# A change to a kernel

A Trainium2 kernel in raw Bass for eight cores. Each change is traced through the code before it is run; then its result is given, and at the end why.

## The reference

~~~python
import numpy as np
import jax
import jax.numpy as jnp
def _softmax(x, axis=-1):
    return jax.nn.softmax(x, axis=axis)
def _gelu(x):
    return jax.nn.gelu(x, approximate=True)
def _silu(x):
    return jax.nn.silu(x)
def _sigmoid(x):
    return jax.nn.sigmoid(x)
def _layernorm(x, axis=-1, eps=1e-05):
    m = jnp.mean(x, axis=axis, keepdims=True)
    v = jnp.var(x, axis=axis, keepdims=True)
    return (x - m) / jnp.sqrt(v + eps)
def _scatter_add(tgt, idx, src, axis=0):
    return tgt.at[idx].add(src)
def _segment_sum(src, seg, n):
    return jax.ops.segment_sum(src, seg, n)
kernel_name = 'mk_adj_resnorm_d2_adj_r2_43e054'
def setup_inputs(seed: int=0):
    np.random.seed(seed)
    _w = jnp.asarray
    def _rec_inputs():
        import jax
        import jax.numpy as jnp
        _gk = jax.random.key(seed)
        x = -9.806e-05 + 1 * jax.random.normal(jax.random.fold_in(_gk, 1), (4096, 64), jnp.float32)
        _w = (1.0 + jnp.arange(4096, dtype=jnp.float32)) ** (-0.5)
        _w = _w / _w.mean()
        _pij = jnp.clip(0.00195312 * _w[:, None] * _w[None, :], 0.0, 1.0)
        _a = jax.random.uniform(jax.random.fold_in(_gk, 2), (4096, 4096)) < _pij
        adj = _a.astype(jnp.int32)
        return (x, adj)
    x, adj = _rec_inputs()
    def _L0_gnn_setup():
        import jax, jax.numpy as jnp
        import numpy as np
        ALPHA = 0.2
        NEG_BIG = -9000000000000000.0
        key = jax.random.key(seed)
        k1, k2, k3, k4, k5 = jax.random.split(key, 5)
        N, M, F_in, F_out = (4096, 4096, 64, 64)
        item_embs = jax.random.normal(k1, (N, F_in), dtype=jnp.float32)
        entity_embs = jax.random.normal(k2, (M, F_in), dtype=jnp.float32)
        adj = jax.random.randint(k3, (N, M), 0, 2, dtype=jnp.int32)
        W = jax.random.normal(k4, (F_in, F_out), dtype=jnp.float32)
        a = jax.random.normal(k5, (2 * F_out, 1), dtype=jnp.float32)
        return {'item_embs': item_embs, 'entity_embs': entity_embs, 'adj': adj, 'W': W, 'a': a}
    _L0_gnn_all = _L0_gnn_setup()
    _L0_gnn_in = {k: v for k, v in _L0_gnn_all.items() if k in ('entity_embs', 'W', 'a')}
    del _L0_gnn_all
    def _L1_gnn_setup():
        import jax, jax.numpy as jnp
        import numpy as np
        N = 4096
        F_IN = 64
        F_OUT = 64
        ALPHA = 0.2
        NEG_INF = -9000000000000000.0
        key = jax.random.key(seed)
        k1, k2, k3, k4 = jax.random.split(key, 4)
        h = jax.random.normal(k1, (N, F_IN), dtype=jnp.float32)
        adj = jax.random.randint(k2, (N, N), 0, 2, dtype=jnp.int32)
        W = jax.random.normal(k3, (F_OUT, F_IN), dtype=jnp.float32) * (1.0 / np.sqrt(F_IN))
        a = jax.random.normal(k4, (2 * F_OUT,), dtype=jnp.float32) * (1.0 / np.sqrt(2 * F_OUT))
        return {'h': h, 'adj': adj, 'W': W, 'a': a}
    _L1_gnn_all = _L1_gnn_setup()
    _L1_gnn_in = {k: v for k, v in _L1_gnn_all.items() if k in ('W', 'a')}
    del _L1_gnn_all
    return {'x': x, 'adj': adj, 'L0_gnn_entity_embs': _L0_gnn_in['entity_embs'], 'L0_gnn_W': _L0_gnn_in['W'], 'L0_gnn_a': _L0_gnn_in['a'], 'L1_gnn_W': _L1_gnn_in['W'], 'L1_gnn_a': _L1_gnn_in['a']}
def reference(x, adj, L0_gnn_entity_embs, L0_gnn_W, L0_gnn_a, L1_gnn_W, L1_gnn_a):
    import jax
    import jax.numpy as jnp
    def _L0_gnn_ref(item_embs, entity_embs, adj, W, a):
        import jax, jax.numpy as jnp
        import numpy as np
        ALPHA = 0.2
        NEG_BIG = -9000000000000000.0
        F_out = W.shape[1]
        Wh = item_embs @ W
        We = entity_embs @ W
        a1 = a[:F_out, 0]
        a2 = a[F_out:, 0]
        scores = (Wh @ a1)[:, None] + (We @ a2)[None, :]
        e = jnp.where(scores > 0, scores, ALPHA * scores)
        e = jnp.where(adj > 0, e, NEG_BIG)
        attention = jax.nn.softmax(e, axis=1)
        entity_emb_weighted = attention @ entity_embs
        h_prime = entity_emb_weighted + item_embs
        return jax.nn.elu(h_prime)
    def _L1_gnn_ref(h, adj, W, a):
        import jax, jax.numpy as jnp
        import numpy as np
        N = 4096
        F_IN = 64
        F_OUT = 64
        ALPHA = 0.2
        NEG_INF = -9000000000000000.0
        Wh = h @ W.T
        a1, a2 = (a[:F_OUT], a[F_OUT:])
        src = Wh @ a1
        dst = Wh @ a2
        e = jax.nn.leaky_relu(src[:, None] + dst[None, :], negative_slope=ALPHA)
        scores = jnp.where(adj > 0, e, NEG_INF)
        attention = jax.nn.softmax(scores, axis=1)
        h_prime = attention @ Wh
        return jax.nn.elu(h_prime)
    x = _layernorm(x + _L0_gnn_ref(x, L0_gnn_entity_embs, adj, L0_gnn_W, L0_gnn_a), axis=-1)
    x = _layernorm(x + _L1_gnn_ref(x, adj, L1_gnn_W, L1_gnn_a), axis=-1)
    return x
_drawn_inputs = setup_inputs
def setup_inputs(seed=0):
    import zlib
    import numpy as np
    out = dict(_drawn_inputs(seed))
    spreads = {}
    factors = {}
    for name, (base, spread) in spreads.items():
        noise = np.random.default_rng([zlib.crc32(name.encode()), seed]).standard_normal(out[name].shape)
        drawn = base * np.exp(spread * noise) if base else spread * noise
        out[name] = jnp.asarray(drawn.astype(out[name].dtype))
    for name, factor in factors.items():
        out[name] = (out[name] * factor).astype(out[name].dtype)
    return out
~~~

## The kernel

This version passes the check below. Parts that the changes do not touch are left out, as marked.

~~~python
from contextlib import ExitStack
import concourse.bass as bass
from concourse import mybir
ALU = mybir.AluOpType
ACT = mybir.ActivationFunctionType
AX = mybir.AxisListType
F32 = mybir.dt.float32
BF16 = mybir.dt.bfloat16
I32 = mybir.dt.int32
P = 128
CORES = 8
QUADS = 4
QUAD = P // QUADS
SLOPE = 0.2
EPS = 1e-5
# ... lines 16 to 21 stand in the diff
OWN_GROUP = 5
CHUNKS = 4
def two_attention_layers(nc, adj, entities, nodes, nodes_T, weights_of_layers, out):
    _, T, F = nodes.shape
    N = T * P
    B = out.shape[0]
    GT = B // P
    G = N // B
    CT = T // CHUNKS
    HALF = P // 2
# ... lines 32 to 38 stand in the diff
    PER = T // QUADS
    STEPS = (G + 1) * T
    FIRST, LAST = G, G + 1
    SPLIT = (OWN_GROUP + 1) * GT
    TILES = (range(T), range(SPLIT), range(SPLIT, T))
# ... lines 44 to 52 stand in the diff
    DEN_AT = 14
# ... lines 54 to 61 left out
    with ExitStack() as ctx:
        def sb(name, shape, dt):
            return ctx.enter_context(nc.sbuf_tensor(name, shape, dt))
        def bank(name, shape):
            return ctx.enter_context(nc.psum_tensor(name, shape, F32))
# ... lines 67 to 79 stand in the diff
        tmp_a = sb("tmp_a", [P, GT, F], F32)
        tmp_b = sb("tmp_b", [P, GT, F], F32)
        nodes_T_sb = sb("nodes_T_sb", [P, B], F32)
# ... lines 83 to 89 stand in the diff
        window_at = sb("window_at", [P, WINDOWS], F32)
# ... lines 91 to 100 left out
        d_col = sb("d_col", [P, 2, T], F32)
        nd8_col = sb("nd8_col", [P, 2, T], F32)
        s_col = sb("s_col", [P, T + GT], F32)
        s8_col = sb("s8_col", [P, GT], F32)
# ... lines 105 to 116 left out
        u_col = sb("u_col", [P, 3, GT], F32)
# ... lines 118 to 121 left out
        score = [bank(f"score{i}", [P, B]) for i in range(BANKS)]
        acc = [bank(f"acc{i}", [P, B]) for i in range(2)]
        rows = bank("rows", [P, B])
# ... lines 125 to 129 left out
        chunk_in = [[sem(f"chunk_in{s}_{c}") for c in range(CHUNKS)] for s in range(SLOTS)]
        nodes_T_in = [sem(f"nodes_T_in{i}") for i in range(2)]
        query_weights_done = sem("query_weights_done")
        query_weights_kept = sem("query_weights_kept")
# ... lines 134 to 139 stand in the diff
        reps_made = sem("reps_made")
# ... lines 141 to 143 left out
        cols0_made = sem("cols0_made")
        own_s_made = sem("own_s_made")
        d1_made = sem("d1_made")
# ... lines 147 to 155 left out
        sum_T_done = sem("sum_T_done")
# ... lines 157 to 163 stand in the diff
        guard_turned = sem("guard_turned")
        guard_read = sem("guard_read")
        u_made = sem("u_made")
        scored = sem("scored")
        filled = sem("filled")
        exped = sem("exped")
# ... lines 170 to 189 left out
        dve_step = sem("dve_step")
        block = ctx.enter_context(nc.Block())
        def layer_of(n):
            return n // G
        def guard_of(k):
            n, jt = divmod(k, T)
            return n if n < G or jt < SPLIT else LAST
        def first_step(m):
            return m * T if m < LAST else G * T + SPLIT if m == LAST else STEPS
        def part_of(m):
            return max(0, m - G + 1)
        def queries_at(n):
            return slice(n * GT, (n + 1) * GT)
        def edge_slot(n):
            return (n if n < G else OWN_GROUP) % SLOTS
        def edges_come(n):
            return 16 * ((n if n < G else OWN_GROUP) // SLOTS + 1)
        def u_at(m):
            return max(0, m - G + 1)
        def s_use(n):
# ... lines 210 to 218 stand in the diff
            return row.unsqueeze(1).to_broadcast([P, count, WINDOWS])
        def wide(column):
            return column.unsqueeze(2).to_broadcast([P, GT, F])
        def over(row, count):
            return row.unsqueeze(1).to_broadcast([P, count, F])
        def den_bank(m):
            return score[0] if m == LAST else acc[m % 2]
# ... lines 226 to 233 stand in the diff
            def load_nodes_T(g):
                h = g % 2 * HALF
                sp.dma_start(nodes_T_sb[h:h + HALF, :], nodes_T[g]).then_inc(nodes_T_in[g % 2], 16)
# ... lines 237 to 241 left out
            sp.wait_ge(chunk_in[0][CHUNKS - 2], 16)
            sp.dma_start(x[:, GT:T, :], nodes[:, GT:T, :]).then_inc(nodes_in, 16)
            for g in range(2, G):
                sp.wait_ge(rows_spread, s_use(g - 2) + 1)
# ... lines 246 to 251 left out
        def _(pool):
            steps = [0]
            def mine(ins):
                steps[0] += 1
                ins.then_inc(pool_step, 1)
                pool.wait_ge(pool_step, steps[0])
# ... lines 258 to 264 stand in the diff
            def add_values(layer):
                rows, count = values[layer], T // 2
                while count >= 1:
                    ins = pool.tensor_tensor(halves[:, 0:count, :], rows[:, 0:count, :],
                                             rows[:, count:2 * count, :], ALU.add)
                    if count == 1:
                        ins.then_inc(values_added, 1)
                    else:
                        mine(ins)
                    rows, count = halves, count // 2
            def bound_keys():
                hi, lo, width, scale = (span[:, 1, i:i + 1] for i in range(4))
# ... lines 277 to 279 left out
                while count > 1:
                    count //= 2
                    mine(pool.tensor_tensor(w_squares[:, 0:count], w_squares[:, 0:count],
# ... lines 283 to 288 stand in the diff
                pool.tensor_tensor(scale, scale, scale, ALU.mult).then_inc(span1_made, 1)
                pool.wait_ge(span1_made, 1)
            def row_sums(rows, to):
                width = F // 2
                while width > 1:
                    mine(pool.tensor_tensor(tmp_a[:, :, 0:width], rows[:, :, 0:width],
                                            rows[:, :, width:2 * width], ALU.add))
                    rows, width = tmp_a, width // 2
# ... lines 297 to 301 left out
            def finish(g):
# ... lines 303 to 323 left out
                mine(pool.tensor_scalar(stats[:, 3, :], stats[:, 2, :], 1.0 / F, EPS, ALU.mult,
                                        ALU.add))
                mine(pool.tensor_tensor(stats[:, 1, :], stats[:, 3, :], half_neg[:, :], ALU.pow))
                pool.tensor_tensor(to, to, wide(stats[:, 1, :]), ALU.mult).then_inc(normed, 1)
                pool.wait_ge(normed, g + 1)
# ... lines 329 to 336 stand in the diff
                    pool.wait_ge(weights_made, g + 1)
                mine(pool.tensor_tensor(z_new[:, :, :], window_columns(z, GT),
                                        per_window(window_at[:, :], GT), ALU.add))
                pool.tensor_scalar(z_new[:, :, :], z_new[:, :, :], TOP, None, ALU.min
                                   ).then_inc(z1_made, 1)
            def add_rest():
                rest, share = halves[:, 0:GT, :], stats[:, 0, :]
# ... lines 344 to 354 left out
            mine(pool.memset(ident[:, :], 0.0))
            mine(pool.affine_select(out=ident[:, :], in_=ident[:, :], compare_op=ALU.not_equal,
                                    fill=1.0, base=0, pattern=[[-1, P]], channel_multiplier=1))
# ... lines 358 to 364 stand in the diff
            pool.wait_ge(consts_made, 1)
# ... lines 366 to 385 left out
        def _(act):
# ... lines 387 to 395 left out
            def exp_step(k):
                act.wait_ge(filled, k + 1)
                if k >= PROBS:
# ... lines 399 to 415 stand in the diff
                    act.wait_ge(den_turned, m)
                nc.scalar.copy(acc_sb[:, 0, :, :], by_tile(acc[m % 2][:, :])).then_inc(acc_kept, 1)
                if m == LAST:
                    return
                act.wait_ge(counted, first_step(m + 1) // QUADS)
                nc.scalar.copy(acc_sb[:, 1, :, :], by_tile(sums[:, :])).then_inc(den_kept, 1)
            def keep_attended(m):
                act.wait_ge(turn_done, m + 1)
# ... lines 424 to 430 stand in the diff
                if m >= 1:
                    act.wait_ge(guard_turned, m)
                nc.scalar.copy(sums_sb[:, :, :], by_tile(guard_bank(m)[:, :])).then_inc(sums_kept, 1)
# ... lines 434 to 440 left out
            def keep_sum_T():
                act.wait_ge(sum_T_done, 1)
                nc.scalar.copy(sum_T[:, :], acc[LAST % 2][0:F, 0:P]).then_inc(sum_T_kept, 1)
            def keep_sum(layer):
                act.wait_ge(sum_done, layer + 1)
                nc.scalar.copy(value_sum[:, layer, :], acc[1][:, P:P + F]).then_inc(sum_kept, 1)
# ... lines 447 to 450 left out
            for k in range(STEPS):
# ... lines 452 to 464 left out
                if n == G:
# ... lines 466 to 469 left out
                    if jt == LAST_SUMS_AT + 2:
                        keep_sums(LAST)
# ... lines 472 to 477 stand in the diff
                        keep_attended(FIRST)
# ... lines 479 to 491 left out
        def _(dve):
            steps = [0]
            def step(ins):
                ins.then_inc(dve_step, 1)
                steps[0] += 1
                return steps[0]
            def mine(ins):
                dve.wait_ge(dve_step, step(ins))
# ... lines 500 to 506 left out
            def other_queries():
                room = few_products.shape[1]
                dve.wait_ge(nodes_in, 16)
                for first in range(GT, T, room):
                    tiles = slice(first, min(first + room, T))
# ... lines 512 to 515 left out
                    dve.wait_ge(dve_step, at)
# ... lines 517 to 520 left out
                    dve.wait_ge(dve_step, at)
            def key_range():
                d, z = d_col[:, 0, :], z_col[:, 0, :]
                hi, lo, width, scale = (span[:, 0, i:i + 1] for i in range(4))
                dve.tensor_reduce(ends[:, 0:1], d, AX.X, ALU.max).then_inc(ends_made, 1)
# ... lines 526 to 533 stand in the diff
                                  ).then_inc(end_diag_made, 1)
                dve.wait_ge(ends_spread, 1)
# ... lines 536 to 541 stand in the diff
                mine(dve.reciprocal(scale, width))
                mine(dve.tensor_scalar(z, d, hi, scale, ALU.subtract, ALU.mult))
                mine(dve.tensor_tensor(z_all[:, :, :], window_columns(z, T),
# ... lines 545 to 550 stand in the diff
                z, h, t, top = (heights[:, i, :] for i in range(4))
                dve.wait_ge(guard_turned, m + 1)
                dve.tensor_reduce(found[:, :, :],
                                  acc[m % 2][:, :].rearrange("p (t q c) -> p t c q", t=GT, q=QUADS
                                                             )[:, :, 0:WINDOWS, :],
                                  AX.X, ALU.add).then_inc(guard_read, 1)
# ... lines 557 to 563 left out
                dve.wait_ge(dve_step, at)
# ... lines 565 to 567 left out
                dve.wait_ge(dve_step, at)
                at = step(dve.tensor_tensor(logs[:, :, :], logs[:, :, :], unseen[:, :, :], ALU.add))
                yield
                dve.wait_ge(dve_step, at)
                at = step(dve.tensor_reduce(z, logs[:, :, :], AX.X, ALU.max))
                yield
                dve.wait_ge(dve_step, at)
# ... lines 575 to 579 left out
                dve.wait_ge(dve_step, at)
                at = step(dve.scalar_tensor_tensor(out=t, in0=h, scalar=lo, in1=s,
                                                   op0=ALU.max, op1=ALU.add))
                yield
                dve.wait_ge(dve_step, at)
                at = step(dve.scalar_tensor_tensor(out=top, in0=t, scalar=SLOPE, in1=t,
# ... lines 586 to 625 stand in the diff
                                  den_bank(m)[:, :].rearrange("p (t q c) -> p t q c", t=GT, q=QUADS
                                                             )[:, :, :, 0],
                                  AX.X, ALU.add).then_inc(den_read, 1)
            def safe_den(n, raw):
# ... lines 630 to 633 left out
                dve.wait_ge(dve_step, at)
# ... lines 635 to 638 left out
                dve.wait_ge(dve_step, at)
# ... lines 640 to 645 left out
            def weigh_parts():
# ... lines 647 to 652 left out
                dve.wait_ge(dve_step, at)
# ... lines 654 to 658 left out
                dve.wait_ge(dve_step, at)
                dve.tensor_scalar(parts[:, 2:4, :], parts[:, 0:2, :], 0.0, None, ALU.min
                                  ).then_inc(parts_made, 1)
            def first_part():
                rows = attended[:, FIRST % 2, :, 0:F]
                read_den(FIRST)
                dve.wait_ge(den_read, FIRST + 1)
                dve.wait_ge(parts_exped, 1)
                dve.wait_ge(attended_made, FIRST + 1)
# ... lines 668 to 676 left out
            def last_part():
                rows = [attended[:, m % 2, :, 0:F] for m in (FIRST, LAST)]
                dve.wait_ge(counted, STEPS // QUADS)
                dve.wait_ge(den_turned, LAST)
                dve.tensor_copy(acc_sb[:, 1, :, :], by_tile(sums[:, :])).then_inc(den_kept, 1)
                read_den(LAST)
                dve.wait_ge(den_read, LAST + 1)
# ... lines 684 to 688 left out
                dve.wait_ge(attended_made, LAST + 1)
                mine(dve.tensor_tensor(rows[1], rows[1], wide(parts[:, 3, :]), ALU.mult))
                mine(dve.tensor_tensor(tmp_b[:, :, :], rows[0], rows[1], ALU.add))
            def add_halves():
# ... lines 693 to 697 left out
                dve.wait_ge(dve_step, at)
            def finish(n, here, to):
# ... lines 700 to 703 left out
                dve.wait_ge(dve_step, at)
                if n < G:
# ... lines 706 to 709 left out
                    dve.wait_ge(dve_step, at)
# ... lines 711 to 715 left out
                dve.wait_ge(dve_step, at)
# ... lines 717 to 720 left out
                dve.wait_ge(dve_step, at)
                at = step(dve.tensor_reduce(stats[:, 0, :], to, AX.X, ALU.add))
                yield
                dve.wait_ge(dve_step, at)
                at = step(dve.tensor_scalar(stats[:, 1, :], stats[:, 0, :], 1.0 / F, None, ALU.mult))
                yield
                dve.wait_ge(dve_step, at)
                at = step(dve.tensor_tensor(to, to, wide(stats[:, 1, :]), ALU.subtract))
                yield
                dve.wait_ge(dve_step, at)
                at = step(dve.tensor_tensor(tmp_a[:, :, :], to, to, ALU.mult))
                yield
                dve.wait_ge(dve_step, at)
                at = step(dve.tensor_reduce(stats[:, 2, :], tmp_a[:, :, :], AX.X, ALU.add))
                yield
                dve.wait_ge(dve_step, at)
# ... lines 737 to 741 left out
            def make_keys():
                at_tiles = queries_at(G - 1)
                d, z = d_col[:, 1, at_tiles], z_col[:, 1, at_tiles]
                dve.wait_ge(normed, G)
                at = step(dve.tensor_tensor(tmp_b[:, :, :], values[1][:, at_tiles, :],
                                            over(w_all[:, 1, KEYS, :], GT), ALU.mult))
                yield
                dve.wait_ge(dve_step, at)
                at = step(dve.tensor_reduce(d, tmp_b[:, :, :], AX.X, ALU.add))
                yield
                dve.wait_ge(dve_step, at)
                dve.tensor_scalar(nd8_col[:, 1, at_tiles], d, -(1 - SLOPE), None, ALU.mult
                                  ).then_inc(d1_made, 1)
                at = step(dve.tensor_scalar(z, d, span[:, 1, 0:1], span[:, 1, 3:4],
                                            ALU.subtract, ALU.mult))
                yield
                dve.wait_ge(dve_step, at)
                dve.wait_ge(weights_made, G)
                at = step(dve.tensor_tensor(z_new[:, :, :], window_columns(z, GT),
                                            per_window(window_at[:, :], GT), ALU.add))
                yield
                dve.wait_ge(dve_step, at)
                dve.tensor_scalar(z_new[:, :, :], z_new[:, :, :], TOP, None, ALU.min
                                  ).then_inc(z1_made, 1)
            def last_results():
                yield from denominators(G - 1)
                yield from add_halves()
# ... lines 769 to 796 stand in the diff
                    dve.tensor_scalar(a_rep[:, layer, which, :], ones[0:F, :],
                                      a_sb[:, layer, which:which + 1], None, ALU.mult
                                      ).then_inc(reps_made, 1)
            dve.wait_ge(w_done, 1)
# ... lines 801 to 807 stand in the diff
            mine(project(values[0][:, :, :], KEYS, d_col[:, 0, :], products))
            dve.wait_ge(consts_made, 1)
# ... lines 810 to 825 stand in the diff
                    next(others, None)
# ... lines 827 to 855 left out
        def _(pe):
            def guard_sums(m):
# ... lines 858 to 864 left out
                tiles = TILES[part]
                for jt in tiles:
# ... lines 867 to 870 left out
                    if jt % CT == 0:
                        pe.wait_ge(chunk_in[edge_slot(n)][jt // CT], edges_come(n))
                    q = jt % QUADS
                    last = pe.matmul(guard_bank(m)[q * QUAD:(q + 1) * QUAD, :],
# ... lines 875 to 877 left out
                    if jt == tiles[-1]:
                        last.then_inc(guard_done, 1)
                    if q == QUADS - 1:
                        yield
            def turn_guard(m):
                pe.wait_ge(sums_kept, m + 1)
# ... lines 884 to 897 stand in the diff
                m = guard_of(k)
                pe.wait_ge(exped, k + 1)
                if k == first_step(m):
# ... lines 901 to 906 left out
                ins = pe.matmul(acc[m % 2][h:h + HALF, :], values[layer_of(n)][:, jt, :],
                                probs[:, k % PROBS, :], start=k < first_step(m) + 2,
                                stop=k >= first_step(m + 1) - 2)
                if k + 1 == first_step(m + 1):
                    ins.then_inc(used, 1)
            def count(b):
# ... lines 913 to 917 left out
                for q in range(QUADS):
                    last = pe.matmul(sums[q * QUAD:(q + 1) * QUAD, :], ones[:, 0:QUAD],
# ... lines 920 to 922 left out
                last.then_inc(counted, 1)
            def use_pair(k):
# ... lines 925 to 931 left out
                if k % QUADS == 2:
                    if n < G and jt == 2 * QUADS - 2:
                        count(n * PER)
# ... lines 935 to 941 stand in the diff
                    else:
                        last = pe.matmul(at[:, t, 0:F], acc_sb[:, 0, t, :], w1T_sb,
                                         start=True, stop=True)
                last.then_inc(turn_done, 1)
            def turn_den(m):
                pe.wait_ge(den_kept, m + 1)
                if m == LAST:
                    pe.wait_ge(exped, STEPS)
# ... lines 950 to 956 stand in the diff
                pe.wait_ge(values_added, 1)
                pe.wait_ge(guard_read, 2)
                pe.matmul(acc[1][:, P:P + F], ones[:, :], halves[:, 0, :], start=True, stop=True
                          ).then_inc(sum_done, 1)
            def spread_s(n):
                h = n % 2 * HALF
                pe.wait_ge(nodes_T_in[n % 2], 16 * (n // 2 + 1))
                if n > 0:
# ... lines 965 to 975 stand in the diff
                pe.matmul(acc[LAST % 2][0:F, 0:P], halves[:, 0, :], ones[:, :], start=True, stop=True
# ... lines 977 to 983 left out
            for layer, w in ((0, w0T_sb), (1, w1_sb)):
                for which in range(2):
                    at = (2 * layer + which) * F
                    last = pe.matmul(sums[:, at:at + F], a_rep[:, layer, which, :], w,
                                     start=True, stop=True)
            last.then_inc(w_done, 1)
            for h in (0, HALF):
                last = pe.matmul(acc[0][h:h + HALF, 0:P], w0T_sb, a_rep[:, 0, QUERIES, :],
                                 start=True, stop=True)
            last.then_inc(query_weights_done, 1)
# ... lines 994 to 998 left out
            pe.transpose(sums[0:2, 0:P], ends[:, :], ident[:, :]).then_inc(ends_turned, 1)
            pe.wait_ge(end_diag_made, 1)
            pe.matmul(sums[:, 0:2], ones[0:2, :], end_diag[:, :], start=True, stop=True
                      ).then_inc(ends_spread, 1)
# ... lines 1003 to 1014 stand in the diff
                fill(k + 1)
# ... lines 1016 to 1028 left out
                if n > 0 and jt == (TURN_DEN_AT if n < G else LAG):
                    turn_den(n - 1)
# ... lines 1031 to 1039 stand in the diff
                    if jt == LAST_SUMS_AT:
                        for _ in guard_sums(LAST):
                            pass
                    if jt == LAST_SUMS_AT + 2:
# ... lines 1044 to 1050 stand in the diff
                        weigh_sum()
                        turn(FIRST)
# ... lines 1053 to 1060 left out
def kernel(x, adj, L0_gnn_entity_embs, L0_gnn_W, L0_gnn_a, L1_gnn_W, L1_gnn_a):
# ... lines 1062 to 1065 left out
    x, e, adj = _np.asarray(x), _np.asarray(L0_gnn_entity_embs), _np.asarray(adj)
    w0, w1 = _np.asarray(L0_gnn_W), _np.asarray(L1_gnn_W)
    N, F = x.shape
    B, T = N // CORES, N // P
    weights = _np.concatenate([w0.T, w1, w1.T, _np.asarray(L0_gnn_a).reshape(2, -1).T,
# ... lines 1071 to 1088 stand in the diff
              for c in range(CORES)]
# ... lines 1090 to 1096 left out
~~~

## The check

Each version is built for the chip and then run in the instruction-level simulator with its race detector on. The run must end, and the outputs must be finite and agree with the reference within bounds. A version can fail by a data race, a semaphore race, a deadlock, NaN or inf, wrong values, a read of memory that it has not written, or a refusal by the build. The simulator fills memory that was never written with NaN and refuses most reads of bytes that still belong to an earlier tile.

## Change 1, to the kernel above

~~~diff
--- before.py
+++ after.py
@@ -16,6 +16,8 @@
 LN2 = 0.6931471805599453
 NOTHING = -1e30
 BIG = 2.0 ** 60
+UNIT = 1.0 / BIG
+MASKED = 112.0
 WINDOWS = 8
 WINDOW = 160.0
 TOP = 80.0
@@ -32,7 +34,6 @@
     OWN = slice(OWN_GROUP * GT, (OWN_GROUP + 1) * GT)
     QUERIES, KEYS = 0, 1
     SLOTS = 3
-    ABSENT = 4
     BANKS = 4
     PROBS = 12
     LAG = 4
@@ -44,9 +45,9 @@
     GUARD_SUMS_AT = (4, 6, 8)
     KEEP_SUMS_AT = 10
     TURN_GUARD_AT = 12
-    GUARD_AT, GUARD_TWICE_AT = 16, 19
+    GUARD_AT, GUARD_TWICE_AT = 16, 18
     S_AT, KEEP_S_AT = 2, 4
-    U_AT, KEEP_U_AT = 24, 26
+    U_AT, KEEP_U_AT = 26, 27
     OWN_S_AT, KEEP_OWN_S_AT = 14, 16
     KEEP_ATTENDED_AT = 9
     TURN_DEN_AT = 10
@@ -67,13 +68,14 @@
         def sem(name):
             return ctx.enter_context(nc.semaphore(name))
         edges = sb("edges", [P, SLOTS, T, B], BF16)
-        absent = sb("absent", [P, ABSENT, QUADS, B], BF16)
         values = [sb("values0", [P, T, F], F32), sb("values1", [P, T, F], F32)]
         x = sb("x", [P, T, F], F32)
         halves = sb("halves", [P, T // 2, F], F32)
         probs = sb("probs", [P, PROBS, B], F32)
         s_row = sb("s_row", [P, 2, B], F32)
-        u_row = sb("u_row", [P, 2, B], F32)
+        u_rows = sb("u_rows", [P, 2, B], BF16)
+        u_wide = sb("u_wide", [P, GT, P], BF16)
+        u_rest = sb("u_rest", [P, 2, GT], F32)
         acc_sb = sb("acc_sb", [P, 2, GT, P], F32)
         sums_sb = sb("sums_sb", [P, GT, P], F32)
         attended = sb("attended", [P, 2, GT, P], F32)
@@ -83,7 +85,9 @@
         query_weights = sb("query_weights", [P, P], F32)
         diag = sb("diag", [P, B], F32)
         ident = sb("ident", [P, P], F32)
-        minus_big = sb("minus_big", [P, P], BF16)
+        ident_b = sb("ident_b", [P, P], BF16)
+        ones_b = sb("ones_b", [P, P], BF16)
+        shift = sb("shift", [P, 2], F32)
         ones = sb("ones", [P, P], F32)
         half = sb("half", [P, 1], F32)
         half_neg = sb("half_neg", [P, GT], F32)
@@ -134,6 +138,8 @@
         rows_spread = sem("rows_spread")
         rows_kept = sem("rows_kept")
         diag_made = sem("diag_made")
+        shift0_made = sem("shift0_made")
+        u_wide_made = sem("u_wide_made")
         consts_made = sem("consts_made")
         blank_made = sem("blank_made")
         ones_made = sem("ones_made")
@@ -157,7 +163,6 @@
         sum_T_kept = sem("sum_T_kept")
         sum_done = sem("sum_done")
         sum_kept = sem("sum_kept")
-        converted = sem("converted")
         primed = sem("primed")
         guard_done = sem("guard_done")
         sums_kept = sem("sums_kept")
@@ -210,9 +215,8 @@
             return 2 * n
         def u_use(m):
             return 2 * m + 1 if m < LAST else 2 * G + 2
-        def u_diag(m):
-            return m if m < G else m + 1
-        S_DIAG = G
+        def u_cells():
+            return u_wide[:, :, :].rearrange("p t (r c) -> p t r c", c=QUAD)
         def window_columns(per_tile, count):
             return per_tile.unsqueeze(2).to_broadcast([P, count, WINDOWS])
         def per_window(row, count):
@@ -226,8 +230,6 @@
         def guard_bank(m):
             return acc[m % 2] if m == LAST else sums
         def by_tile(rows):
-            return rows.rearrange("q (p t) -> q t p", t=GT)
-        def turned(rows):
             return rows.rearrange("q (t p) -> q t p", t=GT)
         @block.sync
         def _(sp):
@@ -258,7 +260,7 @@
             def load(g):
                 if g >= SLOTS:
                     pool.wait_ge(guard_done, g - SLOTS + 1)
-                    pool.wait_ge(converted, PER * (g - SLOTS + 1))
+                    pool.wait_ge(scored, T * (g - SLOTS + 1))
                 for c in range(CHUNKS):
                     pool.dma_start(edges[:, g % SLOTS, c * CT:(c + 1) * CT, :], adj[g, c]
                                    ).then_inc(chunk_in[g % SLOTS][c], 16)
@@ -283,6 +285,8 @@
                                             w_squares[:, count:2 * count], ALU.add))
                 mine(pool.tensor_scalar(lo, w_squares[:, 0:1], 1.02 * F, None, ALU.mult))
                 mine(pool.tensor_tensor(hi, lo, half[:, :], ALU.pow))
+                mine(pool.tensor_scalar(shift[:, 1:2], hi, (1 + SLOPE) * UNIT, MASKED * UNIT,
+                                        ALU.mult, ALU.add))
                 mine(pool.tensor_scalar(lo, hi, -1.0, None, ALU.mult))
                 mine(pool.tensor_scalar(width, hi, 2.0 / (WINDOW * WINDOWS), 1.0, ALU.mult, ALU.max))
                 mine(pool.tensor_tensor(scale, width, half_neg[:, 0:1], ALU.pow))
@@ -329,8 +333,8 @@
             def make_keys(g):
                 d, z = d_col[:, 1, queries_at(g)], z_col[:, 1, queries_at(g)]
                 mine(project(values[1][:, queries_at(g), :], KEYS, d))
-                pool.tensor_scalar(nd8_col[:, 1, queries_at(g)], d, -(1 - SLOPE), None, ALU.mult
-                                   ).then_inc(d1_made, 1)
+                pool.tensor_scalar(nd8_col[:, 1, queries_at(g)], d, -(1 - SLOPE) * UNIT,
+                                   shift[:, 1:2], ALU.mult, ALU.add).then_inc(d1_made, 1)
                 mine(pool.tensor_scalar(z, d, span[:, 1, 0:1], span[:, 1, 3:4],
                                         ALU.subtract, ALU.mult))
                 if g > 0:
@@ -358,7 +362,7 @@
             for k in range(WINDOWS):
                 pool.memset(window_at[:, k:k + 1], k * WINDOW + TOP)
                 pool.memset(window_log[:, k:k + 1], -(k * WINDOW + TOP) - 127.0 * LN2)
-            mine(pool.tensor_scalar(minus_big[:, :], ident[:, :], -BIG, None, ALU.mult))
+            mine(pool.tensor_scalar(ident_b[:, :], ident[:, :], 1.0, None, ALU.mult))
             pool.memset(half[:, :], 0.5)
             pool.memset(half_neg[:, :], -0.5).then_inc(consts_made, 1)
             pool.memset(guard_weights[:, :, :, :], 0.0).then_inc(blank_made, 1)
@@ -399,17 +403,24 @@
                     act.wait_ge(counted, (k - PROBS) // QUADS + 1)
                 n, jt = divmod(k, T)
                 nc.scalar.activation(probs[:, k % PROBS, :], score[k % BANKS][:, :], ACT.Exp,
-                                     bias=d_col[:, layer_of(n), jt:jt + 1]).then_inc(exped, 1)
+                                     bias=d_col[:, layer_of(n), jt:jt + 1], scale=BIG
+                                     ).then_inc(exped, 1)
             def keep_s(n):
                 act.wait_ge(rows_spread, s_use(n) + 1)
                 if n >= 2:
                     act.wait_ge(scored, first_step(n - 1))
-                nc.scalar.copy(s_row[:, n % 2, :], rows[:, :]).then_inc(rows_kept, 1)
+                if n == 0:
+                    act.wait_ge(shift0_made, 1)
+                if n == G:
+                    nc.scalar.copy(s_row[:, n % 2, :], rows[:, :]).then_inc(rows_kept, 1)
+                else:
+                    nc.scalar.activation(s_row[:, n % 2, :], rows[:, :], ACT.Identity,
+                                         bias=shift[:, 0:1]).then_inc(rows_kept, 1)
             def keep_u(m):
                 act.wait_ge(rows_spread, u_use(m) + 1)
                 if m >= 2:
-                    act.wait_ge(scored, first_step(m - 1))
-                nc.scalar.copy(u_row[:, m % 2, :], rows[:, :]).then_inc(rows_kept, 1)
+                    act.wait_ge(filled, first_step(m - 1))
+                nc.scalar.copy(u_rows[:, m % 2, :], rows[:, :]).then_inc(rows_kept, 1)
             def keep_acc(m):
                 act.wait_ge(used, m + 1)
                 if m >= 1:
@@ -424,7 +435,7 @@
                 if m >= 2:
                     act.wait_ge(normed, m - 1)
                 cols = P if m < G else F
-                nc.scalar.copy(attended[:, m % 2, :, 0:cols], turned(acc[m % 2][:, :])[:, :, 0:cols]
+                nc.scalar.copy(attended[:, m % 2, :, 0:cols], by_tile(acc[m % 2][:, :])[:, :, 0:cols]
                                ).then_inc(attended_made, 1)
             def keep_sums(m):
                 act.wait_ge(guard_done, m + 1)
@@ -472,6 +483,7 @@
                     if jt == SPLIT - 1:
                         keep_sum_T()
                     if jt == SPLIT:
+                        keep_u(LAST)
                         keep_acc(FIRST)
                     if jt == SPLIT + 2:
                         keep_sum(1)
@@ -526,8 +538,6 @@
                 mine(dve.tensor_reduce(ends[:, 1:2], d, AX.X, ALU.min))
                 dve.tensor_scalar(ends[:, 1:2], ends[:, 1:2], -1.0, None, ALU.mult
                                   ).then_inc(ends_made, 1)
-                dve.tensor_scalar(nd8_col[:, 0, :], d, -(1 - SLOPE), None, ALU.mult
-                                  ).then_inc(cols0_made, 1)
                 dve.wait_ge(ends_turned, 1)
                 mine(dve.tensor_reduce(end_max[:, :], sums[0:2, 0:P], AX.X, ALU.max))
                 dve.tensor_scalar(end_diag[:, :], ident[0:2, 0:2], end_max[:, :], None, ALU.mult
@@ -536,6 +546,10 @@
                 dve.tensor_copy(hi, sums[:, 0:1]).then_inc(ends_kept, 1)
                 dve.tensor_scalar(lo, sums[:, 1:2], -1.0, None, ALU.mult).then_inc(ends_kept, 1)
                 dve.wait_ge(ends_kept, 2)
+                mine(dve.scalar_tensor_tensor(out=shift[:, 0:1], in0=lo, scalar=-SLOPE, in1=hi,
+                                              op0=ALU.mult, op1=ALU.add))
+                dve.tensor_scalar(shift[:, 0:1], shift[:, 0:1], MASKED, UNIT, ALU.add, ALU.mult
+                                  ).then_inc(shift0_made, 1)
                 mine(dve.tensor_tensor(width, hi, lo, ALU.subtract))
                 mine(dve.tensor_scalar(width, width, 1.0 / (WINDOW * WINDOWS), 1.0,
                                        ALU.mult, ALU.max))
@@ -545,6 +559,9 @@
                                        per_window(window_at[:, :], T), ALU.add))
                 dve.tensor_scalar(z_all[:, :, :], z_all[:, :, :], TOP, None, ALU.min
                                   ).then_inc(z0_made, 1)
+                dve.wait_ge(shift0_made, 1)
+                dve.tensor_scalar(nd8_col[:, 0, :], d, -(1 - SLOPE) * UNIT, shift[:, 0:1],
+                                  ALU.mult, ALU.add).then_inc(cols0_made, 1)
             def guard(m):
                 hi, lo, width = (span[:, m // G, i:i + 1] for i in range(3))
                 s = s_col[:, queries_at(min(m, G))]
@@ -586,40 +603,24 @@
                                                    op0=ALU.mult, op1=ALU.max))
                 yield
                 dve.wait_ge(dve_step, at)
-                if 1 <= m < G:
-                    dve.wait_ge(diag_made, u_diag(m - 1) + 1)
                 dve.scalar_tensor_tensor(out=u_col[:, u_at(m), :], in0=s, scalar=SLOPE, in1=top,
                                          op0=ALU.mult, op1=ALU.subtract).then_inc(u_made, 1)
-            def convert(q):
-                n, b = divmod(q, PER)
-                if n > G:
-                    return
-                tiles = slice(b * QUADS, (b + 1) * QUADS)
-                dve.wait_ge(chunk_in[edge_slot(n)][tiles.start // CT], edges_come(n))
-                if q >= ABSENT:
-                    dve.wait_ge(filled, QUADS * (q - ABSENT + 1))
-                dve.tensor_scalar(absent[:, q % ABSENT, :, :], edges[:, edge_slot(n), tiles, :],
-                                  0.0, None, ALU.is_le).then_inc(converted, 1)
             def score_step(k):
                 n, jt = divmod(k, T)
-                m = guard_of(k)
                 if jt == 0:
                     dve.wait_ge(rows_kept, s_use(n) + 1)
                 if k == 0:
                     dve.wait_ge(cols0_made, 1)
                 if n == G and jt % GT == 0:
                     dve.wait_ge(d1_made, jt // GT + 1)
-                if k == first_step(m):
-                    if m == LAST:
-                        dve.wait_ge(rows_spread, u_use(LAST) + 1)
-                    else:
-                        dve.wait_ge(rows_kept, u_use(m) + 1)
+                if jt % CT == 0:
+                    dve.wait_ge(chunk_in[edge_slot(n)][jt // CT], edges_come(n))
                 if k >= BANKS:
                     dve.wait_ge(exped, k - BANKS + 1)
                 dve.scalar_tensor_tensor(out=score[k % BANKS][:, :], in0=s_row[:, n % 2, :],
                                          scalar=nd8_col[:, layer_of(n), jt:jt + 1],
-                                         in1=rows[:, :] if m == LAST else u_row[:, m % 2, :],
-                                         op0=ALU.max, op1=ALU.add).then_inc(scored, 1)
+                                         in1=edges[:, edge_slot(n), jt, :],
+                                         op0=ALU.max, op1=ALU.min).then_inc(scored, 1)
             def read_den(m):
                 dve.wait_ge(den_turned, m + 1)
                 dve.tensor_reduce(raw_dens[:, m % 2, :],
@@ -769,28 +770,41 @@
                 yield from finish(G - 1, x[:, queries_at(G - 1), :], values[1][:, queries_at(G - 1), :])
                 yield
                 yield from make_keys()
-            def on_diagonal(column):
-                dve.tensor_tensor(diag[:, :].rearrange("q (p t) -> q p t", t=GT),
-                                  ident[:, :].unsqueeze(2).to_broadcast([P, P, GT]),
-                                  column.unsqueeze(1).to_broadcast([P, P, GT]),
-                                  ALU.mult).then_inc(diag_made, 1)
             def guard_row(m):
                 yield from guard(m)
                 yield
                 dve.wait_ge(u_made, m + 1)
-                if 1 <= m < G:
+                layer, first = part_of(m) > 0, u_rest[:, 0, :]
+                if m >= 1:
                     dve.wait_ge(rows_spread, u_use(m - 1) + 1)
-                if m >= G:
-                    dve.wait_ge(rows_spread, u_use(m) if m == FIRST else u_use(FIRST) + 1)
-                on_diagonal(u_col[:, u_at(m), :])
+                at = step(dve.tensor_scalar(first, u_col[:, u_at(m), :], UNIT,
+                                            shift[:, layer:layer + 1], ALU.mult, ALU.subtract))
+                for piece in range(3):
+                    rest, left = u_rest[:, piece % 2, :], u_rest[:, 1 - piece % 2, :]
+                    yield
+                    dve.wait_ge(dve_step, at)
+                    ins = dve.tensor_copy(u_cells()[:, :, :, piece],
+                                          rest.unsqueeze(2).to_broadcast([P, GT, QUADS]))
+                    if piece == 2:
+                        ins.then_inc(u_wide_made, 1)
+                    else:
+                        at = step(ins)
+                        yield
+                        dve.wait_ge(dve_step, at)
+                        at = step(dve.tensor_tensor(left, rest, u_cells()[:, :, 0, piece],
+                                                    ALU.subtract))
             def own_queries_row():
                 dve.wait_ge(own_s_made, 1)
-                mine(dve.tensor_scalar(s8_col[:, :], s_col[:, queries_at(G)], 1 - SLOPE, None,
-                                       ALU.mult))
-                dve.wait_ge(rows_spread, u_use(G - 1) + 1)
-                on_diagonal(s8_col[:, :])
+                mine(dve.tensor_scalar(s8_col[:, :], s_col[:, queries_at(G)], (1 - SLOPE) * UNIT,
+                                       shift[:, 1:2], ALU.mult, ALU.add))
+                dve.tensor_tensor(by_tile(diag[:, :]), ident[:, :].unsqueeze(1).to_broadcast([P, GT, P]),
+                                  s8_col[:, :].unsqueeze(2).to_broadcast([P, GT, P]),
+                                  ALU.mult).then_inc(diag_made, 1)
             dve.memset(ones[:, :], 1.0).then_inc(ones_made, 1)
-            dve.wait_ge(ones_made, 1)
+            dve.memset(ones_b[:, :], 1.0).then_inc(ones_made, 1)
+            dve.memset(u_wide[:, :, :], 0.0).then_inc(ones_made, 1)
+            dve.memset(u_rows[:, 1, :], 0.0).then_inc(ones_made, 1)
+            dve.wait_ge(ones_made, 4)
             dve.wait_ge(weights_in, 16)
             for layer in range(2):
                 for which in range(2):
@@ -801,7 +815,7 @@
             dve.tensor_copy(w_all[:, :, :, :].rearrange("p l c f -> p (l c f)"), sums[:, 0:4 * F]
                             ).then_inc(w_kept, 1)
             dve.wait_ge(query_weights_done, 1)
-            dve.tensor_scalar(query_weights[:, :], acc[0][:, 0:P], 1 - SLOPE, None, ALU.mult
+            dve.tensor_scalar(query_weights[:, :], acc[0][:, 0:P], (1 - SLOPE) * UNIT, None, ALU.mult
                               ).then_inc(query_weights_kept, 1)
             dve.wait_ge(w_kept, 1)
             dve.wait_ge(values_in, 16)
@@ -810,16 +824,12 @@
             key_range()
             dve.wait_ge(first_nodes_in, 16)
             mine(project(x[:, 0:GT, :], QUERIES, s_col[:, 0:GT], products[:, 0:GT, :]))
-            convert(0)
-            convert(1)
             for _ in guard_row(0):
                 pass
             dve.wait_ge(primed, 1)
             for k in range(STEPS):
                 n, jt = divmod(k, T)
                 score_step(k)
-                if jt % QUADS == 2:
-                    convert(k // QUADS + 2)
                 if k == 0:
                     others = other_queries()
                 if k in OTHERS_AT:
@@ -884,14 +894,14 @@
                 if m >= 2:
                     pe.wait_ge(den_read, m - 1)
                 for t in range(GT):
-                    last = pe.transpose(turned(acc[m % 2][:, :])[:, t, :], sums_sb[:, t, :], ident[:, :])
+                    last = pe.transpose(by_tile(acc[m % 2][:, :])[:, t, :], sums_sb[:, t, :], ident[:, :])
                 last.then_inc(guard_turned, 1)
             def fill(k):
-                q, t = divmod(k, QUADS)
-                if t == 0:
-                    pe.wait_ge(converted, q + 1)
+                m, r = guard_of(k), k % QUADS * QUAD
+                if k == first_step(m):
+                    pe.wait_ge(rows_kept, u_use(m) + 1)
                 pe.wait_ge(scored, k + 1)
-                pe.matmul(score[k % BANKS][:, :], minus_big[:, :], absent[:, q % ABSENT, t, :],
+                pe.matmul(score[k % BANKS][:, :], ones_b[r:r + QUAD, :], u_rows[r:r + QUAD, m % 2, :],
                           start=False, stop=True, skip_group_check=True).then_inc(filled, 1)
             def use(k):
                 n, jt = divmod(k, T)
@@ -935,7 +945,7 @@
                     count(k // QUADS)
             def turn(m):
                 pe.wait_ge(acc_kept, m + 1)
-                at = turned(acc[m % 2][:, :])
+                at = by_tile(acc[m % 2][:, :])
                 for t in range(GT):
                     if m < G:
                         last = pe.transpose(at[:, t, :], acc_sb[:, 0, t, :], ident[:, :])
@@ -950,7 +960,7 @@
                 else:
                     pe.wait_ge(attended_made, m + 1)
                 for t in range(GT):
-                    last = pe.transpose(turned(den_bank(m)[:, :])[:, t, :], acc_sb[:, 1, t, :],
+                    last = pe.transpose(by_tile(den_bank(m)[:, :])[:, t, :], acc_sb[:, 1, t, :],
                                         ident[:, :])
                 last.then_inc(den_turned, 1)
             def sum_over_partitions():
@@ -965,11 +975,18 @@
                     pe.wait_ge(rows_kept, s_use(n))
                 pe.matmul(rows[:, :], query_weights[h:h + HALF, :], nodes_T_sb[h:h + HALF, :],
                           start=True, stop=True).then_inc(rows_spread, 1)
-            def spread_diagonal(at, use):
-                pe.wait_ge(diag_made, at + 1)
-                pe.wait_ge(rows_kept, use)
+            def spread_own_s():
+                pe.wait_ge(diag_made, 1)
+                pe.wait_ge(rows_kept, s_use(G))
                 pe.matmul(rows[:, :], ones[:, :], diag[:, :], start=True, stop=True
                           ).then_inc(rows_spread, 1)
+            def spread_u(m):
+                pe.wait_ge(u_wide_made, m + 1)
+                pe.wait_ge(rows_kept, u_use(m))
+                for t in range(GT):
+                    last = pe.matmul(by_tile(rows[:, :])[:, t, :], u_wide[:, t, :], ident_b[:, :],
+                                     start=True, stop=True)
+                last.then_inc(rows_spread, 1)
             def sum_results():
                 pe.wait_ge(values_added, 2)
                 pe.wait_ge(guard_read, LAST + 1)
@@ -1003,12 +1020,11 @@
             for _ in guard_sums(0):
                 pass
             turn_guard(0)
-            pe.wait_ge(converted, 1)
             for i in range(BANKS):
-                last = pe.matmul(score[i][:, :], minus_big[:, :], absent[:, 0, 0, :],
+                last = pe.matmul(score[i][:, :], ones_b[:, :], u_rows[:, 1, :],
                                  start=True, stop=True)
             last.then_inc(primed, 1)
-            spread_diagonal(u_diag(0), u_use(0))
+            spread_u(0)
             for k in range(0, STEPS, 2):
                 n, jt = divmod(k, T)
                 fill(k)
@@ -1031,9 +1047,9 @@
                 if n < G - 1 and jt == S_AT:
                     spread_s(n + 1)
                 if n == G - 1 and jt == OWN_S_AT:
-                    spread_diagonal(S_DIAG, s_use(G))
+                    spread_own_s()
                 if n < G and jt == U_AT:
-                    spread_diagonal(u_diag(n + 1), u_use(n + 1))
+                    spread_u(n + 1)
                 if n == 0 and jt == SUM_AT:
                     sum_over_partitions()
                 if n == G:
@@ -1044,7 +1060,7 @@
                         turn_guard(LAST)
                     if jt == SPLIT - 2:
                         sum_results()
-                        spread_diagonal(u_diag(LAST), u_use(LAST))
+                        spread_u(LAST)
                         for j in range(k + 2 - LAG, k + 2, 2):
                             use_pair(j)
                     if jt == SPLIT:
@@ -1071,18 +1087,18 @@
                                _np.asarray(L1_gnn_a).reshape(2, -1).T], axis=1)
     weights = _np.concatenate([weights, weights], axis=0)
     GT = B // P
-    blocks = adj.reshape(CORES, B, CORES, P, GT)
+    blocks = adj.reshape(CORES, P, GT, CORES, P, GT)
     def by_partition(rows, seq):
         return rows.reshape(CORES, P, GT, F)[seq].transpose(1, 0, 2, 3).reshape(P, T, F)
     def given(core):
         seq = order(core)
-        mine = blocks[seq][:, :, seq].transpose(0, 2, 3, 4, 1)
+        mine = blocks[seq][:, :, :, seq].transpose(0, 3, 4, 5, 2, 1)
         mine = mine.reshape(CORES, CHUNKS, CORES // CHUNKS, P, GT, B).transpose(0, 1, 3, 2, 4, 5)
         return {
             "adj": mine.reshape(CORES, CHUNKS, P, T // CHUNKS, B),
             "entities": by_partition(e, seq),
             "nodes": by_partition(x, seq),
-            "nodes_T": x.reshape(CORES, B, F)[seq].transpose(0, 2, 1),
+            "nodes_T": x.reshape(CORES, P, GT, F)[seq].transpose(0, 3, 2, 1).reshape(CORES, F, B),
             "weights_of_layers": weights,
         }
     arrays = [{f"in_{k}_dram": _np.ascontiguousarray(a) for k, a in given(c).items()}
~~~

### Trace

1. The hunks in order:
- Constants `UNIT`, `MASKED` are new; `ABSENT` goes; `GUARD_TWICE_AT`, `U_AT` and `KEEP_U_AT` move.
- SBUF: `absent`, `u_row` and `minus_big` go; `u_rows`, `u_wide`, `u_rest`, `ident_b`, `ones_b` and `shift` come.
- Semaphores: `shift0_made` and `u_wide_made` come, `converted` goes.
- `u_diag`/`S_DIAG` go and `u_cells` comes; `by_tile` takes the `(t p)` order.
- Pool: `load` waits on `scored`; `bound_keys` writes `shift[:, 1:2]`; `make_keys(g)` scales and shifts `nd8_col`; `ident_b` is made.
- ACT: `exp_step` gets `scale=BIG`; `keep_s` adds `shift`; `keep_u` writes bf16; `keep_u(LAST)` is added.
- DVE: `key_range` makes `shift[:, 0:1]` and the scaled `nd8_col[:, 0, :]`; `convert` goes; `score_step` takes the min with `edges`; `guard_row` splits `u` into three pieces; three memsets are added; `query_weights` is scaled.
- PE: `fill` uses a 32-row strip of `u_rows`; priming reads `u_rows[:, 1, :]`; `spread_own_s` and `spread_u` are new.
- Host: the layouts of `adj` and `nodes_T` follow the new query order.

2. Sizes: T=32, F=64, B=512, GT=4, G=8, CT=8, SPLIT=24, STEPS=288, FIRST=8, LAST=9. `first_step(9)` = 256+24 = 280. SBUF shrinks: `absent` took 4·4·512·2 = 16384 bytes per partition, far above the added buffers.

3. The new arithmetic. `score` = min(max(s_row, nd8), edge). For an edge of 1 the value must be a small positive number of order 2^-60; for 0 the min gives 0. `fill` adds (u·UNIT − shift), and `exp` multiplies by BIG=2^60. An absent edge then carries −shift·BIG, at least 112 down. This holds only if both arguments of the max are in UNIT scale and include the shift. Every writer of `s_row` and `nd8_col` must therefore be listed.

4. Writers of `s_row`: `keep_s(n)` for n<8 adds `shift[:, 0:1]` to rows made with `query_weights` scaled by `(1 - SLOPE) * UNIT`. For n=8 it copies rows made from `s8_col`, which has `(1 - SLOPE) * UNIT` and `shift[:, 1:2]`. Both are right. ACT waits `shift0_made` at n=0, and later uses follow in its queue.

5. Writers of `nd8_col`. Layer 0: `key_range` writes `-(1 - SLOPE) * UNIT, shift[:, 0:1]` after `shift0_made`, and `cols0_made` gates k=0. Layer 1 on Pool: `make_keys(g)` is altered likewise. Is there a third? The DVE has its own `make_keys()`, with `at_tiles = queries_at(G - 1)`, tiles 28 to 31. It holds `dve.tensor_scalar(nd8_col[:, 1, at_tiles], d, -(1 - SLOPE), None, ALU.mult).then_inc(d1_made, 1)`. No hunk touches this line, and `last_results` still runs `yield from make_keys()`. This column remains −0.8·d, neither scaled nor shifted.

6. Following it. `score_step(284)` has n=8, jt=28 and waits `d1_made` for 28//4+1 = 8, the increment of the last group. Its scalar is `nd8_col[:, 1, 28:29]`. For a key with d = −1 the scalar is +0.8, while `s_row` is of order 1e-16. The max is 0.8, and with an edge of 1 the min is 0.8. `fill(284)` adds about −1e-16, which fp32 absorbs. `exp_step(284)` then computes exp(0.8·2^60 + d), about exp(9e17), which is +inf in fp32. The function table gives no relief, since the operand is far beyond the range of fp32 exp.

7. Can every d in those tiles be non-negative, or every edge absent? d is a projection of layer-normalised rows, which have mean zero, over 512 keys, so negative values are plentiful. The adjacency density is near 0.002 on average, so 512 by 512 pairs hold hundreds of edges per core. The inf is met on the given inputs. `use` multiplies the probabilities by `values` of both signs into `acc[1]`, and `count` sums them, so numerator and denominator are not finite; the ratio of the two is NaN.

8. Remaining places: `u_wide`. `rows[i, p]` = u_wide[p, t, i], so partitions 32r, 32r+1 and 32r+2 carry the three pieces and the rest carry the memset zeros. Each 32-row strip sums to u. Three bf16 pieces hold about 24 bits. Rewriting waits `rows_spread` for `u_use(m - 1) + 1`, after the earlier `spread_u`. This closes.

9. `fill` and PSUM. The bank is k%4 and the row strip is 32·(k%4), so each score bank always sees the same strip after priming. The Trainium skill's PSUM page warns of different row tiles writing one bank together; successive fills here never do that. Priming sets the written bits over all columns, and DVE writes leave them alone, so `start=False` adds to the score. This holds.

10. `u_rows` reuse. `keep_u(m)` for m≥2 waits `filled` for `first_step(m - 1)`, the end of the fills of guard m−2. For m=1 slot 1 is also the priming operand; `rows_spread` 4 comes from a later PE matmul, and that skill's TensorE page says matmuls finish in program order. The memset of slot 1 precedes `ones_made` 4, which DVE awaits before making `a_rep`; PE's early waits are left out, but its matmuls consume `a_rep`.

11. Edge slots. `load(g)` now waits `scored` for 32·(g−2), so for g=3 all 32 steps of group 0 are read before refilling. The wait on `guard_done` stays for PE. Score steps wait each chunk at jt=0, 8, 16, 24. These close.

12. Does ACT deadlock at the last part? `fill(280)` waits `rows_kept` 19, made by `keep_u(LAST)` at jt=24, which is k=280. `spread_u(LAST)` is issued at PE k=278, before that fill. If `exp_step(280)` stood before the keeps in the ACT loop, it would wait for `filled` 281 and the two would block. The place of `exp_step(k)` is among the left-out lines, so this stays an open possibility, not a finding.

13. Does the longer `guard_row` end in time? It gains five yields in the piece loop, while doubling starts at 18 and `U_AT` moves to 26. PE has issued fills 26 and 27 when it waits, so DVE can go on to step 30 before blocking. The loop that drives the guards is left out; nothing printed shows a shortage.

14. Weighing. The certain fault is the untouched DVE writer of `nd8_col` for tiles 28 to 31: it overflows `exp` from step 284 on every schedule. The possible stall at step 280 would come earlier, but it rests on an unseen line. The forecast is that the run ends with inf and NaN in the second layer's attention.

Verdict before the run: it produces NaN or inf (chance of passing: 3 in 100).

### Result

The version produced NaN or inf.

~~~text
NonfiniteError: dt.float32@score0_set:[[512, 128], [1, 512]]_acted has 172 nonfinite elements, 0.262451171875%
~~~

## Trying a fix

Step 5 found this writer. The message's `score0` is bank 0, where `score_step(284)` lands (284 mod 4 = 0). Its 172 nonfinite elements are 0.262 percent of 128 × 512, which fits sparse edges at negative `d`. The column needs `UNIT` and `shift[:, 1:2]`.

~~~diff
--- before.py
+++ after.py
@@ -752,6 +752,6 @@
                 yield
                 dve.wait_ge(dve_step, at)
-                dve.tensor_scalar(nd8_col[:, 1, at_tiles], d, -(1 - SLOPE), None, ALU.mult
-                                  ).then_inc(d1_made, 1)
+                dve.tensor_scalar(nd8_col[:, 1, at_tiles], d, -(1 - SLOPE) * UNIT,
+                                  shift[:, 1:2], ALU.mult, ALU.add).then_inc(d1_made, 1)
                 at = step(dve.tensor_scalar(z, d, span[:, 1, 0:1], span[:, 1, 3:4],
                                             ALU.subtract, ALU.mult))
~~~

Tiles 28 to 31 now get the arithmetic that Pool's `make_keys(g)` gives the others. Pool finishes `shift[:, 1:2]` before `span1_made`, and the next DVE instruction already reads `span[:, 1, 3:4]`, written later in `bound_keys`, so no new wait is needed. Counts and space stay the same. A hidden race or value error after step 284 remains possible, but the other printed writers of both score arguments are scaled and shifted. Chance of passing: 90 in 100.

The patched version passed the check.

The run confirms the repair in simulation; the patched version was not run on a chip. It cures the fault: the DVE column now has the scale and shift of the Pool columns. No order is added, and nothing of the change is given up. The check compares outputs only within bounds, so it does not separately prove the precision of the three-piece split. No other printed writer needs mending.

## Why change 1 failed

The deciding rule, that both arguments of the max must share one scale and one shift, comes from the code. Before the change the same DVE line was right, because scores were unscaled and the exponential had no `BIG`. A chip would meet the fault too: by the code's arithmetic `Exp` is given an operand of about 9e17 where `d` is −1 and the edge is present, and its exponential is far beyond fp32 range.

The trace in hindsight. The forecast was right, and by the real cause. Steps 5 and 6 decided it, by listing every writer of `nd8_col` and following the third one to its first use.

Steps 12 and 13 left doubts on left-out lines: where `exp_step` stands beside `keep_u(LAST)`, and how the guards are driven. The patched version keeps both arrangements and ran to its end, so neither stops the simulated run. Step 10 leaned on early PE waits that are left out; the passing run, with the race detector on, reports nothing there. On a chip these were not run.

To carry over. When a change moves a value to another scale, list every writer of each buffer in the new formula on every engine; a helper for the last group, written separately with the same name on another engine, is easily left in the old scale.
